# A change to a kernel

A Trainium2 kernel in raw Bass. Each change is traced through the code before it is run; then its result is given, and at the end why.

## The inputs

From the reference program:

~~~python
kernel_name = 'mk_decoder_preln_d2_seqx_r8_1857c7'
~~~

The reference program's inputs, by name, type and shape:

~~~text
x: float32 [16, 128, 128]
ctx_1024: float32 [16, 128, 128]
mask_1x1xSxS2_ik0: int32 [1, 1, 128, 128]
L0_attn_Wq: float32 [4, 128, 128]
L0_attn_bq: float32 [4, 128]
L0_attn_Wk: float32 [4, 128, 128]
L0_attn_bk: float32 [4, 128]
L0_attn_Wv: float32 [4, 128, 128]
L0_attn_bv: float32 [4, 128]
L0_attn_Wo: float32 [4, 128, 128]
L0_attn_bo: float32 [4, 128]
L0_attn_W1: float32 [4, 128, 512]
L0_attn_b1: float32 [4, 512]
L0_attn_W2: float32 [4, 512, 128]
L0_attn_b2: float32 [4, 128]
L0_attn_ln1_s: float32 [4, 128]
L0_attn_ln1_b: float32 [4, 128]
L0_attn_ln2_s: float32 [4, 128]
L0_attn_ln2_b: float32 [4, 128]
L0_attn_lnf_s: float32 [128]
L0_attn_lnf_b: float32 [128]
L0_xattn_Wq: float32 [128, 128]
L0_xattn_bq: float32 [128]
L0_xattn_Wk: float32 [128, 128]
L0_xattn_bk: float32 [128]
L0_xattn_Wv: float32 [128, 128]
L0_xattn_bv: float32 [128]
L0_xattn_Wo: float32 [128, 128]
L0_xattn_bo: float32 [128]
L0_ffn_w1: float32 [512, 128]
L0_ffn_conv_w: float32 [512, 1, 3]
L0_ffn_conv_b: float32 [512]
L0_ffn_w2: float32 [128, 512]
L1_attn_w_qkv_w: float32 [384, 128]
L1_attn_w_qkv_b: float32 [384]
L1_attn_w_out_w: float32 [128, 128]
L1_attn_w_out_b: float32 [128]
L1_xattn_wqg: float32 [128]
L1_xattn_bqg: float32 [128]
L1_xattn_wkg: float32 [128]
L1_xattn_bkg: float32 [128]
L1_xattn_wvg: float32 [128]
L1_xattn_bvg: float32 [128]
L1_xattn_wql: float32 [128]
L1_xattn_bql: float32 [128]
L1_xattn_wkl: float32 [128]
L1_xattn_bkl: float32 [128]
L1_xattn_wvl: float32 [128]
L1_xattn_bvl: float32 [128]
L1_xattn_wp: float32 [128]
L1_xattn_bp: float32 [128]
L1_ffn_Wg: float32 [8, 128, 512]
L1_ffn_Wu: float32 [8, 128, 512]
L1_ffn_Wd: float32 [8, 512, 128]
~~~

## The kernel

This version passes the check below. Parts that the changes do not touch are left out, as marked.

~~~python
from contextlib import ExitStack
import numpy as np
import concourse.bass as bass
from concourse import mybir
F32 = mybir.dt.float32
BF16 = mybir.dt.bfloat16
I32 = mybir.dt.int32
ALU = mybir.AluOpType
ACT = mybir.ActivationFunctionType
AX = mybir.AxisListType
P = 128
NSEQ = 16
SLOTS = 2
G = 4
HALVES = NSEQ // (SLOTS * G)
W = G * P
L = 4
H, DH = 16, 8
FH = 512
CH = FH // P
EH, ED = 4, 32
NEXP = 8
TOPK = 64
ROUNDS = TOPK // 8
EPS = 1e-5
EPS_ATTN = 1e-6
RSQRT_DH = float(1.0 / np.sqrt(np.float32(DH)))
MAGIC = 12582912.0
NEG = -1e9 * float(np.sqrt(DH))
TAKEN = -3.0e38
FAR = float(2 ** 100)
NEAR = 16
TSTEPS = 8
VA = DH + 2
LN_IN, LN_A, LN_F, LN_B, LN_C, LN_D, LN_E, LN_M = 0, 1, 2 * L + 1, 2 * L + 2, 2 * L + 3, 2 * L + 4, 2 * L + 5, 2 * L + 6
NLN = 2 * L + 7
TR_A, TR_B, TR_D, TR_M = 0, 2 * L, 2 * L + 1, 2 * L + 2
NTR = 2 * L + 3
NB = SLOTS * G
def decoder(nc, x, ctx, mask, aw, acolA, acolB, arow, w2a, bw, bcol, brow, cw, cconv, dw, dcol, drow,
            erow, ecol, mg, mu, md, ident_d, const_d, pos_d, out):
    stack = ExitStack()
    with stack:
        def sb(name, shape, dt=F32):
            return stack.enter_context(nc.sbuf_tensor(name, shape, dt))
        def sem(name):
            return stack.enter_context(nc.semaphore(name))
        def sems(name):
            return [sem(f"{name}{s}") for s in range(SLOTS)]
        def sbs(name, shape, dt=F32):
            return [sb(f"{name}{s}", shape, dt) for s in range(SLOTS)]
        psum = stack.enter_context(nc.psum_tensor("psum", [P, 8, 512], F32))
        def bank(k, n=1):
            return psum[:, k:k + n, :].rearrange("p a c -> p (a c)")
        def bank4(k):
            return psum[:, k, :].rearrange("p (b c) -> p b c", b=G)
# ... lines 57 to 111 left out
        kvs = sbs("kvs", [P, G, P + H])
        den = sbs("den", [P, G, H])
        at = sbs("at", [P, G, P])
        atT = hT
        vaug = sbs("vaug", [P, G, H, VA])
        hqb = [qe[s][:, 0:W // 2].bitcast(BF16).rearrange("p (b c) -> p b c", b=G) for s in range(SLOTS)]
        hqT = [qe[s][:, W // 2:W].bitcast(BF16) for s in range(SLOTS)]
        amax = sbs("amax", [P, G])
        asc = sbs("asc", [P, G])
        deq = sbs("deq", [P, G])
        rsb = [t[:, :, :].rearrange("p b c -> p (b c)") for t in ke]
        cbuf = sbs("cbuf", [P, G, P + 2])
        yT = kk
        kblk = [sb(f"kblk{i}", [P, 4, P]) for i in range(2)]
        S = [sb(f"S{i}", [P, H, P]) for i in range(3)]
        Wk = [sb(f"Wk{i}", [P, H, P]) for i in range(2)]
        far = [sb(f"far{i}", [P, H, P], BF16) for i in range(2)]
        wc_raw = far[0][:, :, :].rearrange("p h k -> p (h k)").bitcast(F32).rearrange("p (a c) -> p a c", a=2)
        cnt, dist, above, ngr, fmul, fadd, okd, okh, theta = ([sb(f"{n}{i}", [P, H]) for i in range(2)] for n in (
            "cnt", "dist", "above", "ngr", "fmul", "fadd", "okd", "okh", "theta"))
        near = sb("near", [P, H, NEAR])
        hit = [sb(f"hit{i}", [P, H, NEAR]) for i in range(2)]
        same = sb("same", [P, H, NEAR])
        picked = sb("picked", [P, H])
        okq = [sb(f"okq{i}", [P, 4]) for i in range(2)]
        bad = [sb(f"bad{i}", [1, 5], I32) for i in range(2)]
        settled_f = [sb(f"settled_f{i}", [1, 1]) for i in range(2)]
        ksum = sbs("ksum", [P, G])
        kmean = sbs("kmean", [P, G, H])
        tmean = sbs("tmean", [P, G, H])
        E = [sb(f"E{i}", [P, H, P]) for i in range(2)]
        PT = [t[:, :, :].rearrange("p c t -> p (c t)").rearrange("p (h k) -> p h k", h=H) for t in big]
        q2b = [t[:, :, :].rearrange("p h k -> p (h k)")[:, 0:G * FH // 2].bitcast(BF16).rearrange("p (b c) -> p b c", b=G) for t in E]
        q2T = [t[:, :, :].rearrange("p h k -> p (h k)")[:, 0:G * FH // 2].bitcast(BF16).rearrange("p (c t) -> p c t", c=CH) for t in PT]
        smax = [sb(f"smax{i}", [P, H]) for i in range(2)]
# ... lines 147 to 149 left out
        seT = sbs("seT", [P, 2 * G, ED])
        ablk = [Wk[0][:, 2 * G * s:2 * G * (s + 1), :] for s in range(SLOTS)]
        sg = qe
        consts_in, attw_in, cw_in, ew_in = sem("consts_in"), sem("attw_in"), sem("cw_in"), sem("ew_in")
        preset = sem("preset")
        x_in, ctx_in, xin_used, ctx_used = sems("x_in"), sems("ctx_in"), sems("xin_used"), sems("ctx_used")
        x_upd, ln_stats, ln_var, ln_veps, ln_rstd, ln_h = (sem(n) for n in ("x_upd", "ln_stats", "ln_var", "ln_veps", "ln_rstd", "ln_h"))
        hT_mm, hT_done = sem("hT_mm"), sem("hT_done")
        wqkv_in, wo_in, w1_in, w2_in, rowf_in = sem("wqkv_in"), sem("wo_in"), sem("w1_in"), sem("w2_in"), sem("rowf_in")
        q_mm, kv_mm, kvs_mm, lin_mm, atT_mm, wo_mm, w1_mm, w2_mm = (sem(n) for n in ("q_mm", "kv_mm", "kvs_mm", "lin_mm", "atT_mm", "wo_mm", "w1_mm", "w2_mm"))
        q_exp, q_relu, q_pos, k_raw, v_raw, k_exp, k_relu, k_pos = (sem(n) for n in ("q_exp", "q_relu", "q_pos", "k_raw", "v_raw", "k_exp", "k_relu", "k_pos"))
        kv_sum, den_eps, den_inv, lin_done, atT_done, xbo_done, xb2_done, hid_done = (sem(n) for n in ("kv_sum", "den_eps", "den_inv", "lin_done", "atT_done", "xbo_done", "xb2_done", "hid_done"))
        f_scaled = sems("f_scaled")
        ctxT_mm, ctxT_done = sem("ctxT_mm"), sem("ctxT_done")
        pq_mm, pk_mm, pv_mm, pq_done, pk_done, pv_done = (sem(n) for n in ("pq_mm", "pk_mm", "pv_mm", "pq_done", "pk_done", "pv_done"))
        xba_done = sems("xba_done")
        kblk_done, s_mm, s_out, m_done, sub_done, exp_done, prob_done = (sem(n) for n in ("kblk_done", "s_mm", "s_out", "m_done", "sub_done", "exp_done", "prob_done"))
        pt_mm, pt_done, o_mm, z_done, o_done = (sem(n) for n in ("pt_mm", "pt_done", "o_mm", "z_done", "o_done"))
        ksum_done, kmean_done, tmean_mm, tmean_done = (sem(n) for n in ("ksum_done", "kmean_done", "tmean_mm", "tmean_done"))
        t_side, far_done, z_mul, z_ready, t_step, ok_done, bad_mm, bad_done = (sem(n) for n in ("t_side", "far_done", "z_mul", "z_ready", "t_step", "ok_done", "bad_mm", "bad_done"))
        oT_mm, oT_done, ao_mm = sem("oT_mm"), sem("oT_done"), sem("ao_mm")
        wq_sem = sem("wq_step")
        wsum_mm, wq_done = sem("wsum_mm"), sem("wq_done")
        c_step = sems("c_step")
        c_q1, c_q1T_mm, c_q1T, c_diag, c_rs_mm, c_rs, c_f1_mm, c_deq, c_tap1, c_conv, c_yT_mm, c_silu = (sem(n) for n in (
            "c_q1", "c_q1T_mm", "c_q1T", "c_diag", "c_rs_mm", "c_rs", "c_f1_mm", "c_deq", "c_tap1", "c_conv", "c_yT_mm", "c_silu"))
        f_conv, s_preset = sem("f_conv"), sem("s_preset")
        c_q2, c_q2T_mm, c_q2T, c_f2_mm = sem("c_q2"), sem("c_q2T_mm"), sem("c_q2T"), sem("c_f2_mm")
        e_mul, e_qk, e_v, e_step = sems("e_mul"), sems("e_qk"), sems("e_v"), sems("e_step")
        e_s_mm, e_sub, e_exp, e_blk, e_o_mm, e_out, e_xb = (sem(n) for n in ("e_s_mm", "e_sub", "e_exp", "e_blk", "e_o_mm", "e_out", "e_xb"))
        wexp_in = [sem("wexp0_in"), sem("wexp1_in")]
        gu_mm, silu_done, hu_done, d_mm, y_mm, y_copy, yT_mm = sem("gu_mm"), sem("silu_done"), sem("hu_done"), sem("d_mm"), sem("y_mm"), sem("y_copy"), sem("yT_mm")
        stored = sem("stored")
        met_pool, met_dve, met_sp = sem("met_pool"), sem("met_dve"), sem("met_sp")
        def nth(s, n):
            return n * SLOTS + (s - (SLOTS - 1))
        def met(eng):
            eng.sem_inc({nc.gpsimd: met_pool, nc.vector: met_dve, nc.sync: met_sp}[eng], 1)
        block = stack.enter_context(nc.Block())
        SL = range(SLOTS)
# ... lines 190 to 197 left out
            def load_x(s, first):
                sp.dma_start(xin[s][:, :, :], xv[:, bass.ds(first, G), :]).then_inc(x_in[s], 16)
            def load_ctx(s, first):
                sp.dma_start(ctxt[s][:, :, :], cv[:, bass.ds(first, G), :]).then_inc(ctx_in[s], 16)
            def layer(t, l):
                return t[bass.ds(l, 1)].rearrange("o p c -> (o p) c")
            def row(l, a, b):
                return arow[bass.ds(l, 1), a * P:b * P].to_broadcast([P, (b - a) * P])
            def load_qkv(l):
                sp.dma_start(wqkv[:, :], layer(aw, l)[:, 0:3 * P]).then_inc(wqkv_in, 16)
                sp.dma_start(colA[:, :], layer(acolA, l)).then_inc(wqkv_in, 16)
                sp.dma_start(rowkv[:, :], row(l, 0, 2)).then_inc(wqkv_in, 16)
            def load_out(l):
                sp.dma_start(wo[:, :], layer(aw, l)[:, 3 * P:4 * P]).then_inc(wo_in, 16)
                sp.dma_start(rowo[:, :], row(l, 2, 3)).then_inc(wo_in, 16)
            def load_up(l):
                sp.dma_start(w1[:, :], layer(aw, l)[:, 4 * P:8 * P]).then_inc(w1_in, 16)
                sp.dma_start(colB[:, :], layer(acolB, l)).then_inc(w1_in, 16)
            def load_down(l):
                sp.dma_start(w2[:, :, :].rearrange("p a c -> p (a c)"), layer(w2a, l)).then_inc(w2_in, 16)
                sp.dma_start(row2[:, :], row(l, 3, 4)).then_inc(w2_in, 16)
            def load_expert(k, e):
                sp.dma_start(wg[k][:, :], layer(mg, e)).then_inc(wexp_in[k], 16)
                sp.dma_start(wu[k][:, :], layer(mu, e)).then_inc(wexp_in[k], 16)
                sp.dma_start(wd[k][:, :, :].rearrange("p a c -> p (a c)"), layer(md, e)).then_inc(wexp_in[k], 16)
# ... lines 223 to 262 left out
        def _(pool):
# ... lines 264 to 281 left out
            def ln_rsqrt(s, n):
                pool.wait_ge(ln_var, nth(s, n + 1))
                met(pool)
                pool.tensor_scalar(veps[s][:, :], mv[s][:, :, 1], EPS, None, ALU.add).then_inc(ln_veps, 1)
                pool.wait_ge(ln_veps, nth(s, n + 1))
                pool.tensor_tensor(rstd[s][:, :], veps[s][:, :], neg_half[:, :], ALU.pow).then_inc(ln_rstd, 1)
            def bc(row):
                return row.unsqueeze(1).to_broadcast([P, G, P])
            def core(off, hf, att):
                def spread(b):
                    s, c = b // G, b % G
                    if c == 0:
                        pool.wait_ge(pk_done, nth(s, hf * 2 + att + 1))
                    if b >= 2:
                        pool.wait_ge(s_mm, hf * (2 * NB) + (off + b - 1))
                    pool.tensor_tensor(kblk[b % 2][:, :, :],
                                       kT[s][:, c * P:(c + 1) * P].unsqueeze(1).to_broadcast([P, 4, P]),
                                       head_in_quad.unsqueeze(2).to_broadcast([P, 4, P]), ALU.mult).then_inc(kblk_done, 1)
                def candidates(b):
                    t = b % 2
                    n = hf * NB + b
                    pool.wait_ge(t_side, (hf * NB + b) * 4 + 3)
                    if b >= 2:
                        pool.wait_ge(prob_done, n - 1)
                    pool.tensor_tensor(Wk[t][:, :, :], S[b % 3][:, :, :], ngr[t][:, :].unsqueeze(2).to_broadcast([P, H, P]), ALU.mult).then_inc(z_mul, 1)
                    pool.wait_ge(z_mul, n + 1)
                    pool.wait_ge(far_done, n + 1)
                    pool.tensor_tensor(Wk[t][:, :, :], Wk[t][:, :, :], far[t][:, :, :], ALU.subtract).then_inc(z_ready, 1)
                for b in range(2):
                    spread(b)
                if att == 1:
                    candidates(0)
                for b in range(NB):
                    pool.wait_ge(m_done, hf * (2 * NB) + (off + b + 1))
                    if b >= 2:
                        pool.wait_ge(pt_mm, hf * (8 * NB) + 4 * (off + b - 1))
                    pool.tensor_tensor(E[b % 2][:, :, :], S[b % 3][:, :, :],
                                       smax[b % 2][:, :].unsqueeze(2).to_broadcast([P, H, P]), ALU.subtract).then_inc(sub_done, 1)
                    if b + 2 < NB:
                        spread(b + 2)
                    if att == 1 and b + 1 < NB:
                        candidates(b + 1)
            with pool.Fori(0, HALVES) as hf:
                n0 = hf * NLN
                for s in SL:
                    ln_rsqrt(s, n0 + LN_IN)
                with pool.Fori(0, L) as l:
                    i = hf * L + l
                    for s in SL:
                        ln_rsqrt(s, n0 + l * 2 + LN_A)
                    for s in SL:
                        pool.wait_ge(k_raw, nth(s, i + 1))
                        met(pool)
                        pool.tensor_scalar(kp[s][:, :, :], kk[s][:, :, :], 0.0, None, ALU.max).then_inc(k_relu, 1)
                    pool.wait_ge(wo_in, i * 32 + 32)
                    for s in SL:
# ... lines 338 to 377 left out
                for s in SL:
                    pool.wait_ge(e_step[s], hf * 5 + 5)
                    pool.tensor_tensor(ablk[s][:, :, :].rearrange("p a (q e) -> p a q e", q=EH),
                                       seT[s][:, :, :].unsqueeze(2).to_broadcast([P, 2 * G, EH, ED]),
                                       quad_of.unsqueeze(1).unsqueeze(3).to_broadcast([P, 2 * G, EH, ED]), ALU.mult).then_inc(e_blk, 1)
                for s in SL:
                    ln_rsqrt(s, n0 + LN_M)
        @block.scalar
        def _(act):
            def hT_copy(s, m, k, scale=None, bias=None):
                act.wait_ge(hT_mm, nth(s, m + 1))
                if scale is None:
                    act.copy(hT[s][:, :], bank(k)).then_inc(hT_done, 1)
                else:
                    act.activation(hT[s][:, :], bank(k), ACT.Identity, bias=bias, scale=scale).then_inc(hT_done, 1)
            def copy_probs(off, hf, a):
                for g in range(4):
                    act.wait_ge(pt_mm, hf * (8 * NB) + 4 * (off + a) + g + 1)
                    if g == 0 and a >= 2:
                        act.wait_ge(o_mm, hf * (2 * NB) + (off + a - 1))
                    act.copy(PT[a % 2][:, 4 * g:4 * g + 4, :].rearrange("p h k -> p (h k)"), bank(4 + g % 2)).then_inc(pt_done, 1)
            def exponentials(off, hf, a):
                act.wait_ge(sub_done, hf * (2 * NB) + (off + a + 1))
                act.activation(E[a % 2][:, :, :], E[a % 2][:, :, :], ACT.Exp, scale=RSQRT_DH).then_inc(exp_done, 1)
            def core_cross(hf):
                for b in range(NB + 2):
                    if 1 <= b <= NB:
                        exponentials(0, hf, b - 1)
                    if b >= 2:
                        copy_probs(0, hf, b - 2)
            def core_topk(hf):
                def scores_out(b):
                    act.wait_ge(s_mm, hf * (2 * NB) + (NB + b + 1))
                    if b >= 3:
                        act.wait_ge(prob_done, hf * NB + (b - 2))
                    act.copy(S[b % 3][:, :, :].rearrange("p h k -> p (h k)"), bank(0, 4)).then_inc(s_out, 1)
                scores_out(0)
                for b in range(NB + 2):
                    if b >= 2:
                        copy_probs(NB, hf, b - 2)
                    if 1 <= b <= NB:
                        exponentials(NB, hf, b - 1)
                    if b < NB:
                        act.wait_ge(t_side, hf * (4 * NB) + 4 * (b + 1))
                        for hd in range(H):
                            ins = act.activation(far[b % 2][:, hd, :], far[b % 2][:, hd, :], ACT.Identity,
                                                 bias=fadd[b % 2][:, hd:hd + 1], scale=fmul[b % 2][:, hd:hd + 1])
                        ins.then_inc(far_done, 1)
                    if b + 1 < NB:
                        scores_out(b + 1)
            act.wait_ge(preset, 1)
            with act.Fori(0, HALVES) as hf:
                with act.Fori(0, L) as l:
                    i = hf * L + l
                    m = hf * NTR + l * 2
                    act.wait_ge(wqkv_in, i * 48 + 48)
                    for s in SL:
                        hT_copy(s, m, 4 * s, colA[:, 0:1], colA[:, 1:2])
                    for s in SL:
                        act.wait_ge(q_mm, nth(s, i + 1))
                        act.activation(qe[s][:, :], bank(4 * s + 1), ACT.Exp, bias=colA[:, 2:3]).then_inc(q_exp, 1)
                        act.wait_ge(k_raw, nth(s, i + 1))
                        act.activation(ke[s][:, :, :], kk[s][:, :, :], ACT.Exp).then_inc(k_exp, 1)
                    for s in SL:
                        act.wait_ge(atT_mm, nth(s, i + 1))
                        act.copy(atT[s][:, :], bank(4 * s)).then_inc(atT_done, 1)
# ... lines 444 to 520 left out
        def _(pe):
            def transposes(dst, src, eye, last_sem):
                for b in range(G):
                    mm = pe.transpose(dst[:, b * P:(b + 1) * P], src[:, b, :], eye)
                mm.then_inc(last_sem, 1)
            def hT_tr(s, n, k):
                pe.wait_ge(ln_h, nth(s, n + 1))
                transposes(bank(k), h[s], ident[:, :], hT_mm)
            def project(att, hf):
                w = watt[att]
                for s in SL:
                    pe.wait_ge(hT_done, nth(s, hf * NTR + ((TR_B, TR_D)[att] + 1)))
                    kvT = ctxT[s] if att == 0 else hT[s]
                    pe.matmul(bank(4 * s + 2), w[:, P:2 * P], kvT[:, :], start=True, stop=True).then_inc(pk_mm, 1)
                    pe.matmul(bank(4 * s + 1), w[:, 0:P], hT[s][:, :], start=True, stop=True).then_inc(pq_mm, 1)
                    for b in range(G):
                        mm = pe.matmul(bank4(4 * s + 3)[:, b, :], kvT[:, b * P:(b + 1) * P], w[:, 2 * P:3 * P], start=True, stop=True)
                    mm.then_inc(pv_mm, 1)
            def mean_scores(hf):
                for s in SL:
                    pe.wait_ge(pq_done, nth(s, hf * 2 + 2))
                    pe.wait_ge(kmean_done, nth(s, hf + 1))
                    for b in range(G):
                        mm = pe.matmul(bank(4 * s + 1)[:, b * H:(b + 1) * H], qT[s][:, b * P:(b + 1) * P], kmean[s][:, b, :], start=True, stop=True)
                    mm.then_inc(tmean_mm, 1)
            def core(off, hf, att):
                probs = exp_done if att == 0 else prob_done
                nprobs = hf * NB if att == 1 else hf * (2 * NB)
                pe.wait_ge(pv_done, nth(SLOTS - 1, hf * 2 + att + 1))
                pe.wait_ge(pq_done, nth(SLOTS - 1, hf * 2 + att + 1))
                if att == 1:
                    pe.wait_ge(tmean_done, nth(SLOTS - 1, hf + 1))
                def scores(b):
                    s, c = b // G, b % G
                    n = hf * (2 * NB) + (off + b)
                    pe.wait_ge(kblk_done, n + 1)
                    if b >= 1:
                        pe.wait_ge(s_out, n)
                    for q in range(4):
                        mm = pe.matmul(bank(q), qT[s][32 * q:32 * q + 32, c * P:(c + 1) * P],
                                       kblk[b % 2][32 * q:32 * q + 32, :, :].rearrange("p h k -> p (h k)"), start=True, stop=True)
                    mm.then_inc(s_mm, 1)
                def outputs(a):
                    s, c = a // G, a % G
                    n = hf * (2 * NB) + (off + a)
                    pe.wait_ge(probs, nprobs + ((off if att == 0 else 0) + a + 1))
                    for g in range(4):
                        if a >= 1 or g >= 2:
                            pe.wait_ge(pt_done, n * 4 + (g - 1))
                        for j in range(4):
                            mm = pe.transpose(bank(4 + g % 2)[:, j * P:(j + 1) * P], E[a % 2][:, 4 * g + j, :], ident[:, :])
                        mm.then_inc(pt_mm, 1)
                    pe.wait_ge(pt_done, n * 4 + 4)
                    if a >= 2:
                        pe.wait_ge(o_done, n - 1)
                    for hd in range(H):
                        mm = pe.matmul(bank(6 + a % 2)[:, hd * VA:(hd + 1) * VA], PT[a % 2][:, hd, :], vaug[s][:, c, hd, :], start=True, stop=True)
                    mm.then_inc(o_mm, 1)
                def settled_rows(b):
                    pe.wait_ge(ok_done, hf * NB + (b + 1))
                    pe.matmul(bank(6 + b % 2)[:, 200:204], ones[:, :], okq[b % 2][:, :], start=True, stop=True).then_inc(bad_mm, 1)
                scores(0)
                for b in range(NB + 2):
                    if b >= 2:
                        outputs(b - 2)
                    if b + 1 < NB:
                        scores(b + 1)
                    if att == 1 and 1 <= b <= NB:
                        settled_rows(b - 1)
                for s in SL:
                    pe.wait_ge(o_done, hf * (2 * NB) + (off + G * (s + 1)))
                    transposes(bank(s), at[s], ident[:, :], oT_mm)
                for s in SL:
                    pe.wait_ge(oT_done, nth(s, hf * 2 + att + 1))
                    for b in range(G):
                        mm = pe.matmul(bank4(2 + s)[:, b, :], atT[s][:, b * P:(b + 1) * P], watt[att][:, 3 * P:4 * P], start=True, stop=True)
                    mm.then_inc(ao_mm, 1)
            pe.wait_ge(consts_in, 64)
            pe.wait_ge(preset, 1)
            pe.wait_ge(wq_sem, 2)
            pe.matmul(bank(7)[:, 0:2], ones[:, :], wsum[:, :], start=True, stop=True).then_inc(wsum_mm, 1)
            with pe.Fori(0, HALVES) as hf:
                n0 = hf * NLN
                with pe.Fori(0, L) as l:
# ... lines 605 to 747 left out
        def _(dve):
            def layer_norm(s, n, src=None):
                src = xs[s] if src is None else src
                for b in range(G):
                    ins = dve.bn_stats(stats[s][:, b, :], src[:, b, :])
                ins.then_inc(ln_stats, 1)
                dve.wait_ge(ln_stats, nth(s, n + 1))
                met(dve)
                for b in range(G):
                    ins = dve.bn_aggr(mv[s][:, b, :], stats[s][:, b, :])
                ins.then_inc(ln_var, 1)
            def normalize(s, n, src=None):
                src = xs[s] if src is None else src
                dve.wait_ge(ln_rstd, nth(s, n + 1))
                for b in range(G):
                    ins = dve.tensor_scalar(h[s][:, b, :], src[:, b, :], mv[s][:, b, 0:1], rstd[s][:, b:b + 1], ALU.subtract, ALU.mult)
                ins.then_inc(ln_h, 1)
            def ln(n):
                for s in SL:
                    dve.wait_ge(x_upd, nth(s, n))
                    layer_norm(s, n)
                for s in SL:
                    normalize(s, n)
            def values(att, hf):
                for s in SL:
                    dve.wait_ge(pv_mm, nth(s, hf * 2 + att + 1))
                    for b in range(G):
                        ins = dve.tensor_tensor(vaug[s][:, b, :, 0:DH], bank4(4 * s + 3)[:, b, :].rearrange("p (h d) -> p h d", h=H),
                                                ratt[att][:, 0:P].rearrange("p (h d) -> p h d", h=H), ALU.add)
                    ins.then_inc(pv_done, 1)
            def head_outputs(off, hf, a):
                n = hf * (2 * NB) + (off + a)
                dve.wait_ge(o_mm, n + 1)
                o = bank(6 + a % 2)[:, 0:H * VA].rearrange("p (h d) -> p h d", h=H)
                dve.reciprocal(zden[a % 2][:, :], o[:, :, DH]).then_inc(z_done, 1)
                dve.wait_ge(z_done, n + 1)
                dve.tensor_tensor(at[a // G][:, a % G, :].rearrange("p (h d) -> p h d", h=H), o[:, :, 0:DH],
                                  zden[a % 2][:, :].unsqueeze(2).to_broadcast([P, H, DH]), ALU.mult).then_inc(o_done, 1)
            def above_mean(hf, b):
                t, s, c = b % 2, b // G, b % G
# ... lines 788 to 791 left out
                for hd in range(H):
                    ins = dve.tensor_scalar(far[t][:, hd, :], S[b % 3][:, hd, :], tmean[s][:, c, hd:hd + 1], 0.0, ALU.is_ge, ALU.add,
                                            accum_out=cnt[t][:, hd:hd + 1])
                ins.then_inc(t_side, 1)
                dve.wait_ge(t_side, k + 1)
                dve.tensor_scalar(above[t][:, :], cnt[t][:, :], float(TOPK), None, ALU.is_ge)
                dve.tensor_scalar(okd[t][:, :], cnt[t][:, :], -1.0, TOPK - 0.5, ALU.mult, ALU.add)
                dve.tensor_scalar(dist[t][:, :], cnt[t][:, :], TOPK - 0.5, None, ALU.subtract).then_inc(t_side, 1)
                dve.wait_ge(t_side, k + 2)
                dve.tensor_tensor(dist[t][:, :], dist[t][:, :], okd[t][:, :], ALU.max)
                dve.tensor_scalar(ngr[t][:, :], above[t][:, :], -2.0, 1.0, ALU.mult, ALU.add)
                dve.tensor_scalar(fmul[t][:, :], above[t][:, :], -2.0 * FAR, FAR, ALU.mult, ALU.add)
                dve.tensor_scalar(fadd[t][:, :], above[t][:, :], FAR, None, ALU.mult).then_inc(t_side, 1)
                dve.wait_ge(t_side, k + 3)
                dve.tensor_scalar(okd[t][:, :], dist[t][:, :], NEAR - 1.0, None, ALU.is_le)
                dve.tensor_tensor(hit[t][:, :, :], half_count.unsqueeze(1).to_broadcast([P, H, NEAR]),
                                  dist[t][:, :].unsqueeze(2).to_broadcast([P, H, NEAR]), ALU.is_equal).then_inc(t_side, 1)
            def short_way(hf, b):
                t = b % 2
                k = (hf * NB + b) * TSTEPS
                dve.wait_ge(z_ready, hf * NB + (b + 1))
                met(dve)
                for hd in range(H):
                    ins = dve.max(near[:, hd, 0:8], Wk[t][:, hd, :])
                ins.then_inc(t_step, 1)
                dve.wait_ge(t_step, k + 1)
                met(dve)
                for hd in range(H):
                    ins = dve.match_replace(Wk[t][:, hd, :], near[:, hd, 0:8], Wk[t][:, hd, :], TAKEN)
                ins.then_inc(t_step, 1)
                dve.wait_ge(t_step, k + 2)
                met(dve)
                for hd in range(H):
                    ins = dve.max(near[:, hd, 8:16], Wk[t][:, hd, :])
                ins.then_inc(t_step, 1)
                dve.wait_ge(t_step, k + 3)
                dve.tensor_tensor(same[:, :, :], hit[t][:, :, :], near[:, :, :], ALU.mult).then_inc(t_step, 1)
                dve.wait_ge(t_step, k + 4)
                dve.tensor_reduce(picked[:, :], same[:, :, :], AX.X, ALU.add).then_inc(t_step, 1)
                dve.wait_ge(t_step, k + 5)
                dve.tensor_tensor(theta[t][:, :], picked[:, :], ngr[t][:, :], ALU.mult)
                dve.tensor_tensor(same[:, :, :], near[:, :, :], picked[:, :].unsqueeze(2).to_broadcast([P, H, NEAR]), ALU.is_equal).then_inc(t_step, 1)
                dve.wait_ge(t_step, k + 6)
                dve.tensor_reduce(okh[t][:, :], same[:, :, :], AX.X, ALU.add).then_inc(t_step, 1)
                dve.wait_ge(t_step, k + 7)
                dve.scalar_tensor_tensor(okh[t][:, :], okh[t][:, :], 1.0, okd[t][:, :], ALU.is_equal, ALU.mult).then_inc(t_step, 1)
                dve.wait_ge(t_step, k + 8)
                dve.tensor_reduce(okq[t][:, :], okh[t][:, :].rearrange("p (q j) -> p q j", j=4), AX.X, ALU.add).then_inc(ok_done, 1)
            def long_way(b, q):
                t = b % 2
                heads = range(4 * q, 4 * q + 4)
                dve.drain()
                for r in range(ROUNDS):
                    src = S[b % 3] if r == 0 else Wk[t]
                    for hd in heads:
                        dve.max(near[:, hd, 0:8], src[:, hd, :])
                    dve.drain()
                    for hd in heads:
                        dve.match_replace(Wk[t][:, hd, :], near[:, hd, 0:8], src[:, hd, :], TAKEN)
                    dve.drain()
                for hd in heads:
                    dve.scalar_tensor_tensor(E[b % 2][:, hd, :], Wk[t][:, hd, :], TAKEN, E[b % 2][:, hd, :], ALU.is_equal, ALU.mult)
            def keep_from_theta(b, heads):
                for hd in heads:
                    dve.scalar_tensor_tensor(E[b % 2][:, hd, :], S[b % 3][:, hd, :], theta[b % 2][:, hd:hd + 1], E[b % 2][:, hd, :], ALU.is_ge, ALU.mult)
            def weights(hf, b):
                t = b % 2
                n = hf * NB + b
                dve.wait_ge(bad_mm, n + 1)
                dve.tensor_scalar(bad[t][0:1, 0:4], bank(6 + t)[0:1, 200:204], -1.0, float(4 * P), ALU.mult, ALU.add)
                dve.tensor_reduce(settled_f[t][0:1, 0:1], bank(6 + t)[0:1, 200:204], AX.X, ALU.add).then_inc(bad_done, 1)
                dve.wait_ge(bad_done, n * 2 + 1)
                dve.tensor_scalar(bad[t][0:1, 4:5], settled_f[t][0:1, 0:1], 1.0, None, ALU.mult).then_inc(bad_done, 1)
                dve.wait_ge(exp_done, hf * (2 * NB) + (NB + b + 1))
                dve.wait_ge(bad_done, n * 2 + 2)
                met(dve)
                settled = dve.value_load(bad[t][0:1, 4:5], min_val=0, max_val=H * P)
                with dve.If(settled < H * P):
                    for q in range(4):
                        unsettled = dve.value_load(bad[t][0:1, q:q + 1], min_val=0, max_val=4 * P)
                        with dve.If(unsettled > 0):
                            long_way(b, q)
                        with dve.Else():
                            keep_from_theta(b, range(4 * q, 4 * q + 4))
                with dve.Else():
                    keep_from_theta(b, range(H))
                dve.drain()
                dve.sem_inc(prob_done, 1)
            def residual(att, hf, n):
                for s in SL:
                    dve.wait_ge(ao_mm, nth(s, hf * 2 + att + 1))
                    dve.wait_ge(xba_done[s], hf * 3 + (1, 3)[att])
                    dve.tensor_tensor(xs[s][:, :, :], bank4(2 + s), xb[s][:, :, :], ALU.add).then_inc(x_upd, 1)
            def act_scales(s, n):
                dve.wait_ge(c_step[s], n + 1)
                dve.tensor_scalar(amax[s][:, :], amax[s][:, :], 1e-5, None, ALU.max).then_inc(c_step[s], 1)
                dve.wait_ge(c_step[s], n + 2)
                dve.reciprocal(asc[s][:, :], amax[s][:, :]).then_inc(c_step[s], 1)
                dve.wait_ge(c_step[s], n + 3)
                dve.tensor_scalar(asc[s][:, :], asc[s][:, :], 127.0, None, ALU.mult).then_inc(c_step[s], 1)
            dve.wait_ge(consts_in, 64)
            dve.wait_ge(preset, 1)
            dve.tensor_copy(identb[:, :], ident[:, :])
# ... lines 895 to 904 left out
            dve.wait_ge(wq_sem, 6)
            dve.tensor_scalar(wc_raw[:, :, :], wc_raw[:, :, :], MAGIC, 1.0, ALU.subtract, ALU.min).then_inc(wq_sem, 1)
            dve.wait_ge(wq_sem, 7)
            dve.tensor_scalar(wcq[:, :, :], wc_raw[:, :, :], -1.0, None, ALU.max).then_inc(wq_done, 1)
            dve.wait_ge(rowf_in, 16)
            dve.wait_ge(attw_in, 16 * 6)
            dve.wait_ge(ew_in, 32)
            with dve.Fori(0, HALVES) as hf:
# ... lines 913 to 921 left out
                with dve.Fori(0, L) as l:
# ... lines 923 to 925 left out
                    for s in SL:
                        dve.wait_ge(kv_mm, nth(s, i + 1))
                        kv = bank(4 * s + 2, 2).rearrange("p (b c) -> p b c", b=G)
                        dve.tensor_tensor(kk[s][:, :, :], kv[:, :, 0:P], rowkv[:, 0:P].unsqueeze(1).to_broadcast([P, G, P]), ALU.add).then_inc(k_raw, 1)
                        dve.tensor_tensor(vv[s][:, :, 0:P], kv[:, :, P:2 * P], rowkv[:, P:2 * P].unsqueeze(1).to_broadcast([P, G, P]), ALU.add).then_inc(v_raw, 1)
                        dve.wait_ge(q_exp, nth(s, i + 1))
                        dve.tensor_scalar(qT[s][:, :], bank(4 * s + 1), colA[:, 2:3], 0.0, ALU.add, ALU.max).then_inc(q_relu, 1)
# ... lines 933 to 938 left out
                    for s in SL:
# ... lines 940 to 942 left out
                        dve.tensor_tensor(kvs[s][:, :, P:P + H], kv[:, :, P:P + 1].to_broadcast([P, G, H]),
                                          head_of.unsqueeze(1).to_broadcast([P, G, H]), ALU.mult).then_inc(kv_sum, 1)
                    for s in SL:
                        dve.wait_ge(lin_mm, nth(s, i + 1))
                        o = bank(4 * s + 2, 2).rearrange("p (b c) -> p b c", b=G)
                        dve.tensor_scalar(den[s][:, :, :], o[:, :, P:P + H], EPS_ATTN, None, ALU.add).then_inc(den_eps, 1)
                        dve.wait_ge(den_eps, nth(s, i + 1))
                        dve.reciprocal(den[s][:, :, :], den[s][:, :, :]).then_inc(den_inv, 1)
                        dve.wait_ge(den_inv, nth(s, i + 1))
                        dve.tensor_tensor(at[s][:, :, :].rearrange("p b (h d) -> p b h d", h=H), o[:, :, 0:P].rearrange("p b (h d) -> p b h d", h=H),
                                          den[s][:, :, :].unsqueeze(3).to_broadcast([P, G, H, DH]), ALU.mult).then_inc(lin_done, 1)
                    for s in SL:
                        dve.wait_ge(wo_mm, nth(s, i + 1))
# ... lines 956 to 963 left out
                for s in SL:
                    dve.wait_ge(ln_h, nth(s, n0 + (LN_F + 1)))
                    dve.tensor_tensor(h[s][:, :, :], h[s][:, :, :], rowf[:, 0:P].unsqueeze(1).to_broadcast([P, G, P]), ALU.mult).then_inc(f_scaled[s], 1)
                    dve.wait_ge(f_scaled[s], hf * 2 + 1)
                    dve.tensor_tensor(h[s][:, :, :], h[s][:, :, :], rowf[:, P:2 * P].unsqueeze(1).to_broadcast([P, G, P]), ALU.add).then_inc(f_scaled[s], 1)
                    dve.wait_ge(f_scaled[s], hf * 2 + 2)
                    dve.tensor_tensor(xs[s][:, :, :], xin[s][:, :, :], h[s][:, :, :], ALU.add).then_inc(x_upd, 1)
# ... lines 971 to 976 left out
                for b in range(NB + 3):
                    if b < NB:
# ... lines 979 to 982 left out
                        if b >= 2:
                            dve.wait_ge(sub_done, n - 1)
                        met(dve)
                        dve.copy_predicated(S[b % 3][:, :, :], maskt[:, :].unsqueeze(1).to_broadcast([P, H, P]),
                                            bank(0, 4).rearrange("p (h k) -> p h k", h=H)).then_inc(s_out, 1)
                        dve.wait_ge(s_out, n + 1)
                        dve.tensor_reduce(smax[b % 2][:, :], S[b % 3][:, :, :], AX.X, ALU.max).then_inc(m_done, 1)
                    if b >= 3:
                        head_outputs(0, hf, b - 3)
# ... lines 992 to 994 left out
                for s in SL:
                    dve.wait_ge(ln_h, nth(s, n0 + (LN_C + 1)))
                    dve.tensor_reduce(amax[s][:, :], h[s][:, :, :], AX.X, ALU.max, apply_absolute_value=True).then_inc(c_step[s], 1)
                    act_scales(s, cs)
                    dve.tensor_scalar(deq[s][:, :], amax[s][:, :], 1.0 / 127.0, None, ALU.mult).then_inc(c_step[s], 1)
                    dve.wait_ge(c_step[s], cs + 5)
                    dve.tensor_tensor(yT[s][:, :, :], ident[:, :].unsqueeze(1).to_broadcast([P, G, P]),
                                      deq[s][:, :].unsqueeze(2).to_broadcast([P, G, P]), ALU.mult).then_inc(c_diag, 1)
                    for b in range(G):
                        ins = dve.tensor_scalar(h[s][:, b, :], h[s][:, b, :], asc[s][:, b:b + 1], MAGIC, ALU.mult, ALU.add)
                    ins.then_inc(c_step[s], 1)
                    dve.wait_ge(c_step[s], cs + 6)
                    dve.tensor_scalar(h[s][:, :, :], h[s][:, :, :], MAGIC, 127.0, ALU.subtract, ALU.min).then_inc(c_step[s], 1)
                    dve.wait_ge(c_step[s], cs + 7)
                    dve.tensor_scalar(hqb[s][:, :, :], h[s][:, :, :], -128.0, None, ALU.max).then_inc(c_q1, 1)
                for c in range(CH):
                    for s in SL:
# ... lines 1012 to 1022 left out
                for s in SL:
# ... lines 1024 to 1031 left out
                    dve.wait_ge(c_step[s], cs + 12)
                    dve.tensor_scalar(q2b[s][:, :, :], big[s][:, :, :], MAGIC, 127.0, ALU.subtract, ALU.min).then_inc(c_step[s], 1)
                    dve.wait_ge(c_step[s], cs + 13)
                    dve.tensor_scalar(q2b[s][:, :, :], q2b[s][:, :, :], -128.0, None, ALU.max).then_inc(c_q2, 1)
                for s in SL:
                    dve.wait_ge(c_f2_mm, nth(s, hf + 1))
# ... lines 1038 to 1042 left out
                for s in SL:
                    dve.wait_ge(pk_done, nth(s, hf * 2 + 2))
                    dve.tensor_reduce(ksum[s][:, :], kT[s][:, :].rearrange("p (b t) -> p b t", b=G), AX.X, ALU.add).then_inc(ksum_done, 1)
                    dve.wait_ge(ksum_done, nth(s, hf + 1))
                    dve.tensor_tensor(kmean[s][:, :, :], ksum[s][:, :].unsqueeze(2).to_broadcast([P, G, H]),
                                      head_of.unsqueeze(1).to_broadcast([P, G, H]), ALU.mult).then_inc(kmean_done, 1)
                for b in range(NB + 3):
                    if b < NB:
                        above_mean(hf, b)
                    if b >= 3:
                        head_outputs(NB, hf, b - 3)
                    if 1 <= b <= NB:
                        short_way(hf, b - 1)
                    if b < NB:
                        dve.wait_ge(s_out, hf * (2 * NB) + (NB + b + 1))
                        if b >= 2:
                            dve.wait_ge(sub_done, hf * (2 * NB) + (NB + b - 1))
                        dve.tensor_reduce(smax[b % 2][:, :], S[b % 3][:, :, :], AX.X, ALU.max).then_inc(m_done, 1)
                    if 1 <= b <= NB:
                        weights(hf, b - 1)
                residual(1, hf, n0 + LN_D)
                ln(n0 + LN_E)
                for s in SL:
                    e = hf * 5
                    sc = bank(4 + s)[:, 0:2 * G * ED].rearrange("p (a e) -> p a e", a=2 * G)
                    dve.wait_ge(e_s_mm, nth(s, hf + 1))
                    dve.tensor_reduce(sm[s][:, :], sc, AX.X, ALU.max).then_inc(e_step[s], 1)
                    dve.wait_ge(e_step[s], e + 1)
                    dve.tensor_tensor(se[s][:, :, :], sc, sm[s][:, :].unsqueeze(2).to_broadcast([P, 2 * G, ED]), ALU.subtract).then_inc(e_sub, 1)
                for s in SL:
                    e = hf * 5
                    dve.wait_ge(e_exp, nth(s, hf + 1))
                    dve.tensor_reduce(sm[s][:, :], se[s][:, :, :], AX.X, ALU.add).then_inc(e_step[s], 1)
                    dve.wait_ge(e_step[s], e + 2)
                    dve.reciprocal(sm[s][:, :], sm[s][:, :]).then_inc(e_step[s], 1)
                    dve.wait_ge(e_step[s], e + 3)
                    dve.tensor_tensor(se[s][:, :, :], se[s][:, :, :], sm[s][:, :].unsqueeze(2).to_broadcast([P, 2 * G, ED]), ALU.mult).then_inc(e_step[s], 1)
                    dve.wait_ge(e_step[s], e + 4)
                    dve.transpose(seT[s][:, :, :].rearrange("p a e -> p (a e)"), se[s][:, :, :].rearrange("p a e -> p (a e)")).then_inc(e_step[s], 1)
                for s in SL:
                    dve.wait_ge(e_o_mm, nth(s, hf + 1))
                    dve.scalar_tensor_tensor(h[s][:, :, :], bank4(s), 2.0, rowe[:, 8, :].unsqueeze(1).to_broadcast([P, G, P]), ALU.mult, ALU.mult).then_inc(e_out, 1)
                    dve.wait_ge(e_out, nth(s, hf + 1))
                    dve.wait_ge(e_xb, nth(s, hf + 1))
# ... lines 1087 to 1103 left out
def kernel(x, ctx_1024, mask_1x1xSxS2_ik0, **w):
    import concourse.bacc as _bacc
    from concourse.bass_utils import run_bass_kernel_spmd as _run
    def a(name):
        return np.asarray(w[name])
    def rows(*vs):
        return np.concatenate([np.asarray(v).reshape(1, -1) for v in vs], axis=1)
    def cols(*vs):
        return np.stack([np.asarray(v).reshape(-1) for v in vs], axis=1)
    def chunked(m):
        m = m.reshape(m.shape[:-2] + (CH, P, m.shape[-1]))
        return np.moveaxis(m, -3, -2).reshape(m.shape[:-3] + (P, CH * m.shape[-1]))
# ... lines 1116 to 1149 left out
    for name, v in ins.items():
        v = np.ascontiguousarray(v)
        arrays[f"in_{name}"] = v
        args.append(nc.dram_tensor(f"in_{name}", v.shape, mybir.dt.from_np(v.dtype), kind="ExternalInput").ap())
    out = nc.dram_tensor("out_x", (NSEQ, P, P), F32, kind="ExternalOutput").ap()
# ... lines 1155 to 1158 left out
~~~

## The check

Each version is built for the chip and then run in the instruction-level simulator with its race detector on. The run must end, and the outputs must be finite and agree with the reference within bounds. A version can fail by a data race, a semaphore race, a deadlock, NaN or inf, wrong values, a read of memory that it has not written, or a refusal by the build. The simulator fills memory that was never written with NaN and refuses most reads of bytes that still belong to an earlier tile.

## Change 1, to the kernel above

~~~diff
--- before.py
+++ after.py
@@ -124,6 +124,7 @@
         yT = kk
         kblk = [sb(f"kblk{i}", [P, 4, P]) for i in range(2)]
         S = [sb(f"S{i}", [P, H, P]) for i in range(3)]
+        keep = sb("keep", [P, H, P], BF16)
         Wk = [sb(f"Wk{i}", [P, H, P]) for i in range(2)]
         far = [sb(f"far{i}", [P, H, P], BF16) for i in range(2)]
         wc_raw = far[0][:, :, :].rearrange("p h k -> p (h k)").bitcast(F32).rearrange("p (a c) -> p a c", a=2)
@@ -166,7 +167,7 @@
         kblk_done, s_mm, s_out, m_done, sub_done, exp_done, prob_done = (sem(n) for n in ("kblk_done", "s_mm", "s_out", "m_done", "sub_done", "exp_done", "prob_done"))
         pt_mm, pt_done, o_mm, z_done, o_done = (sem(n) for n in ("pt_mm", "pt_done", "o_mm", "z_done", "o_done"))
         ksum_done, kmean_done, tmean_mm, tmean_done = (sem(n) for n in ("ksum_done", "kmean_done", "tmean_mm", "tmean_done"))
-        t_side, far_done, z_mul, z_ready, t_step, ok_done, bad_mm, bad_done = (sem(n) for n in ("t_side", "far_done", "z_mul", "z_ready", "t_step", "ok_done", "bad_mm", "bad_done"))
+        t_side, far_done, z_mul, z_ready, keep_ready, keep_done, t_step, ok_done, bad_mm, bad_done = (sem(n) for n in ("t_side", "far_done", "z_mul", "z_ready", "keep_ready", "keep_done", "t_step", "ok_done", "bad_mm", "bad_done"))
         oT_mm, oT_done, ao_mm = sem("oT_mm"), sem("oT_done"), sem("ao_mm")
         wq_sem = sem("wq_step")
         wsum_mm, wq_done = sem("wsum_mm"), sem("wq_done")
@@ -311,15 +312,27 @@
                     spread(b)
                 if att == 1:
                     candidates(0)
-                for b in range(NB):
-                    pool.wait_ge(m_done, hf * (2 * NB) + (off + b + 1))
-                    if b >= 2:
-                        pool.wait_ge(pt_mm, hf * (8 * NB) + 4 * (off + b - 1))
-                    pool.tensor_tensor(E[b % 2][:, :, :], S[b % 3][:, :, :],
-                                       smax[b % 2][:, :].unsqueeze(2).to_broadcast([P, H, P]), ALU.subtract).then_inc(sub_done, 1)
-                    if b + 2 < NB:
+                for b in range(NB + att):
+                    if b + 2 < NB and att == 1:
                         spread(b + 2)
-                    if att == 1 and b + 1 < NB:
+                    if b >= 1 and att == 1:
+                        pool.wait_ge(ok_done, hf * NB + b)
+                        pool.tensor_tensor(keep[:, :, :], S[(b - 1) % 3][:, :, :],
+                                           theta[(b - 1) % 2][:, :].unsqueeze(2).to_broadcast([P, H, P]), ALU.is_ge).then_inc(keep_ready, 1)
+                    if b < NB:
+                        pool.wait_ge(m_done, hf * (2 * NB) + (off + b + 1))
+                        if b >= 2:
+                            pool.wait_ge(pt_mm, hf * (8 * NB) + 4 * (off + b - 1))
+                        pool.tensor_tensor(E[b % 2][:, :, :], S[b % 3][:, :, :],
+                                           smax[b % 2][:, :].unsqueeze(2).to_broadcast([P, H, P]), ALU.subtract).then_inc(sub_done, 1)
+                    if b + 2 < NB and att == 0:
+                        spread(b + 2)
+                    if b >= 1 and att == 1:
+                        pool.wait_ge(keep_ready, hf * NB + b)
+                        pool.wait_ge(keep_done, hf * NB + b)
+                        pool.wait_ge(exp_done, hf * (2 * NB) + (NB + b))
+                        pool.tensor_tensor(E[(b - 1) % 2][:, :, :], E[(b - 1) % 2][:, :, :], keep[:, :, :], ALU.mult).then_inc(prob_done, 1)
+                    if b + 1 < NB and att == 1:
                         candidates(b + 1)
             with pool.Fori(0, HALVES) as hf:
                 n0 = hf * NLN
@@ -413,8 +426,6 @@
                     act.copy(S[b % 3][:, :, :].rearrange("p h k -> p (h k)"), bank(0, 4)).then_inc(s_out, 1)
                 scores_out(0)
                 for b in range(NB + 2):
-                    if b >= 2:
-                        copy_probs(NB, hf, b - 2)
                     if 1 <= b <= NB:
                         exponentials(NB, hf, b - 1)
                     if b < NB:
@@ -425,6 +436,8 @@
                         ins.then_inc(far_done, 1)
                     if b + 1 < NB:
                         scores_out(b + 1)
+                    if b >= 2:
+                        copy_probs(NB, hf, b - 2)
             act.wait_ge(preset, 1)
             with act.Fori(0, HALVES) as hf:
                 with act.Fori(0, L) as l:
@@ -581,9 +594,11 @@
                     pe.matmul(bank(6 + b % 2)[:, 200:204], ones[:, :], okq[b % 2][:, :], start=True, stop=True).then_inc(bad_mm, 1)
                 scores(0)
                 for b in range(NB + 2):
+                    if b + 1 < NB and att == 1:
+                        scores(b + 1)
                     if b >= 2:
                         outputs(b - 2)
-                    if b + 1 < NB:
+                    if b + 1 < NB and att == 0:
                         scores(b + 1)
                     if att == 1 and 1 <= b <= NB:
                         settled_rows(b - 1)
@@ -850,11 +865,8 @@
                         dve.match_replace(Wk[t][:, hd, :], near[:, hd, 0:8], src[:, hd, :], TAKEN)
                     dve.drain()
                 for hd in heads:
-                    dve.scalar_tensor_tensor(E[b % 2][:, hd, :], Wk[t][:, hd, :], TAKEN, E[b % 2][:, hd, :], ALU.is_equal, ALU.mult)
-            def keep_from_theta(b, heads):
-                for hd in heads:
-                    dve.scalar_tensor_tensor(E[b % 2][:, hd, :], S[b % 3][:, hd, :], theta[b % 2][:, hd:hd + 1], E[b % 2][:, hd, :], ALU.is_ge, ALU.mult)
-            def weights(hf, b):
+                    dve.tensor_scalar(keep[:, hd, :], Wk[t][:, hd, :], TAKEN, None, ALU.is_equal)
+            def unsettled_rows(hf, b):
                 t = b % 2
                 n = hf * NB + b
                 dve.wait_ge(bad_mm, n + 1)
@@ -862,21 +874,17 @@
                 dve.tensor_reduce(settled_f[t][0:1, 0:1], bank(6 + t)[0:1, 200:204], AX.X, ALU.add).then_inc(bad_done, 1)
                 dve.wait_ge(bad_done, n * 2 + 1)
                 dve.tensor_scalar(bad[t][0:1, 4:5], settled_f[t][0:1, 0:1], 1.0, None, ALU.mult).then_inc(bad_done, 1)
-                dve.wait_ge(exp_done, hf * (2 * NB) + (NB + b + 1))
                 dve.wait_ge(bad_done, n * 2 + 2)
                 met(dve)
                 settled = dve.value_load(bad[t][0:1, 4:5], min_val=0, max_val=H * P)
                 with dve.If(settled < H * P):
+                    dve.wait_ge(keep_ready, n + 1)
                     for q in range(4):
                         unsettled = dve.value_load(bad[t][0:1, q:q + 1], min_val=0, max_val=4 * P)
                         with dve.If(unsettled > 0):
                             long_way(b, q)
-                        with dve.Else():
-                            keep_from_theta(b, range(4 * q, 4 * q + 4))
-                with dve.Else():
-                    keep_from_theta(b, range(H))
-                dve.drain()
-                dve.sem_inc(prob_done, 1)
+                    dve.drain()
+                dve.sem_inc(keep_done, 1)
             def residual(att, hf, n):
                 for s in SL:
                     dve.wait_ge(ao_mm, nth(s, hf * 2 + att + 1))
@@ -1059,7 +1067,7 @@
                             dve.wait_ge(sub_done, hf * (2 * NB) + (NB + b - 1))
                         dve.tensor_reduce(smax[b % 2][:, :], S[b % 3][:, :, :], AX.X, ALU.max).then_inc(m_done, 1)
                     if 1 <= b <= NB:
-                        weights(hf, b - 1)
+                        unsettled_rows(hf, b - 1)
                 residual(1, hf, n0 + LN_D)
                 ln(n0 + LN_E)
                 for s in SL:
~~~

### Trace

1. Hunks in the diff's order.
- Adds `keep`, [128, 16, 128] BF16 in SBUF, 4096 bytes per partition, one copy.
- Adds semaphores `keep_ready` and `keep_done`.
- Pool `core`: for att 1 the loop has NB + 1 = 9 trips, `spread(b + 2)` moves to the front, a comparison writes `keep`, and a multiply by `keep` increments `prob_done`. For att 0 the order stays sub, then spread.
- Scalar `core_topk`: `copy_probs` moves to the end of each trip.
- PE `core`: for att 1 `scores(b + 1)` goes ahead of `outputs(b - 2)`.
- DVE: `long_way` writes `keep` instead of E; `keep_from_theta` goes; `weights` becomes `unsettled_rows`, which drops the `exp_done` wait and increments `keep_done`.
- The DVE call is renamed.

2. Space and names. 4 KiB of growth is small, and the total cannot be formed because the allocation lines are partly left out. The printed semaphores come to about 140 of the 256 on the core, of which some are reserved, so two more likely fit. The names are created before their uses.

3. Operand legality. `pool.tensor_tensor(keep[:, :, :], S[(b - 1) % 3]..., theta..., ALU.is_ge)` has F32 SBUF inputs and a BF16 SBUF output; no PSUM operand reaches Pool. The multiply has F32 and BF16 inputs, the mix that `candidates` already uses with `far`. The Trainium skill does not list comparison ops per engine. 0 and 1 are exact in BF16.

4. Values. Formerly E was multiplied by S >= theta, or by Wk == TAKEN for an unsettled quad. Now Pool fills `keep` for all 16 heads, and `long_way` overwrites four heads of an unsettled quad only. Does the overwrite land after the fill? `dve.wait_ge(keep_ready, n + 1)` stands in the outer If, ahead of any `long_way`. Does the multiply see it? A drain precedes `sem_inc(keep_done, 1)`, and the multiply waits `keep_done >= hf*8 + b`. The product is the same.

5. Is `keep_done` safe without a drain when all rows are settled? Nothing then writes `keep` on DVE. The PSUM reads of `bank(6 + t)` finished before `wait_ge(bad_done, n * 2 + 2)`. PE overwrites that bank in `outputs(b)`, which waits for `prob_done`, which follows `keep_done`. The chain replaces the old one.

6. Theta. DVE writes theta[t] at step 6 and waits `t_step` k + 6 before `ok_done`; Pool waits `ok_done >= hf*8 + b` for block b - 1. For b = 1 that is 1, from `short_way(0)`. Can theta[0] be rewritten for block 2 while Pool compares block 0? `short_way(2)` waits `z_ready` 3, from `candidates(2)` at Pool trip 1, after `prob_done >= 1`, the multiply of block 0, which itself waited `keep_ready`. Ordered.

7. S reuse. `scores_out(b)` waits `prob_done >= b - 2`, block b - 3. With b = 3 it needs the multiply of block 0, which follows the comparison reading S[0], the sub on S[0] (through `exp_done`) and any `long_way` (through `keep_done`). Ordered.

8. Single `keep`. Comparison of block b - 1 against the multiply of block b - 2 reading `keep`: for Pool trips 2 to 7, `candidates(b)` at the end of the prior trip waits `prob_done >= b - 1`, just that multiply. At trip 8 `candidates(8)` does not exist, so the comparison of block 7 follows the multiply of block 6 with only `ok_done >= 8` between. Does that read race the write? Both are Pool instructions over the same partitions. The skill's GPSIMD page says consecutive Pool instructions are no barrier between cores, but each core takes its own 16 partitions in turn, so on the chip core k likely writes its share of `keep` only after its own share of the multiply; whether the race detector credits that is open. The write-after-write is closed by the `keep_ready` wait. A DVE rewrite of `keep` for block 7 waits for `keep_ready` 8, later than that multiply on the same cores.

9. E. Sub of block b writes E[b % 2] after `pt_mm` 4(8 + b - 1), all transposes of block b - 2, themselves after that block's multiply. The exponential waits `sub_done`, the multiply waits `exp_done >= 8 + b`, and PE waits `prob_done`. No DVE access to E remains in this stage. DVE later writes E through `q2b` in the next half, after PE has read it and `ao_mm` has been waited.

10. Wk. `candidates(b + 1)` rewrites Wk[(b + 1) % 2] after `prob_done >= b`, so block b - 1 has its `keep_done` and its long way is over. The comparison itself never reads Wk.

11. Deadlock, first trips of half 0. Pool: spread 0 and 1, then `candidates(0)` waits `far_done` 1. PE `scores(0)`, Act `scores_out(0)`, DVE `above_mean(0)` (partly left out, not guessed at), Act far 0, then `z_ready` 1. Pool trip 0: `spread(2)` needs `s_mm` 1; sub 0 needs `m_done` 1, from DVE trip 0; `candidates(1)` needs `far_done` 2. Act trip 0 does `scores_out(1)`, fed by PE `scores(1)` with `kblk_done` 2; Act trip 1 then does exponential 0 and far 1. It closes.

12. Middle trip b = 4. PE: `scores(5)` needs `spread(5)` from Pool trip 3 and `s_out` of block 4. `outputs(2)` needs `prob_done` 3 from Pool trip 3, and Act's `copy_probs(2)` at the end of Act trip 4, behind `scores_out(5)`, which needs `scores(5)` already issued ahead and `prob_done` 3. This matches the two reorderings. `settled_rows(3)` needs `ok_done` 4 at DVE trip 4, whose `head_outputs(1)` needs `outputs(1)` from PE trip 3. Pool: compare 3 needs `ok_done` 4; sub 4 needs `m_done` 5 and `pt_mm` of block 2; multiply 3 needs `keep_done` 4 after `settled_rows(3)` and exponential 3 at Act trip 4. DVE waits for `sub_done` of block 2 only. Each of these dependencies points backward or earlier in the trip.

13. Last trips. Pool trip 8 compares and multiplies block 7: `ok_done` 8 and `keep_done` 8 come from DVE trip 8, `exp_done` from Act trip 8. PE trip 9 runs `outputs(7)` with `prob_done` 8; Act trip 9 copies. Totals are 8 per half for `keep_ready`, `keep_done` and `prob_done`, which agrees with `hf * NB`.

14. Semaphore sources. `prob_done` is now incremented by Pool only, `keep_ready` by Pool only, `keep_done` by DVE only. A threshold is met by one engine's ordered increments. The `keep_ready` wait in the If has no `met(dve)` after it, unlike the one before the first `value_load`; the following load reads `bad`, already ordered by the earlier `bad_done` wait, and the writes to `keep` come behind the wait on the same sequencer and after a drain.

15. PSUM. Banks 0 to 3 are rewritten by `scores(b + 1)` only after `s_out` of block b. The closing transposes into banks 0 and 1 come after `outputs(7)`. Bank 6 + b % 2 for `settled_rows` follows `head_outputs` of two blocks before, by DVE order before `ok_done`.

16. Weighing. No fault is met first. The riskiest access is the write of `keep` at Pool trip 8, which rests on same-core order alone; behind it stand the unseen space total and `is_ge` on Pool. The version is expected to pass.

Verdict before the run: it passes the check (chance of passing: 77 in 100).

### Result

The version was refused by the build.

~~~text
AssertionError: tensor_tensor on nc.gpsimd: is_ge with in0 dt.float32, in1 dt.float32 and out dt.bfloat16 has no Pool-engine datapath: with a floating-point out the Pool engine runs only pow, or add, subtract and mult on floating-point inputs (neuron-cc: NCC_IBIR766 "the Pool engine only supports pow/add/subtract/mult for float TensorTensor", or NCC_IXCG966 / NCC_IXCG083 when in0 is a 32- or 64-bit integer); use nc.vector.tensor_tensor
  line 1163, in kernel: decoder(nc, *args, out)
  line 263, in decoder: @block.gpsimd
  line 373, in _: core(NB, hf, 1)
  line 320, in core: pool.tensor_tensor(keep[:, :, :], S[(b - 1) % 3][:, :, :],
~~~

## Trying a fix

The build refuses the `keep` comparison in Pool `core`: `tensor_tensor` with `is_ge`, `in0` and `in1` float32 and a bfloat16 output. For a float output Pool's `tensor_tensor` has only `pow`, or `add`, `subtract` and `mult` on float inputs. Change 1 added this line; step 3 accepted it by dtype and memory alone. The call reached is `core(NB, hf, 1)`. The new multiply into E and the printed Pool products and subtractions use allowed ops.

As a `tensor_tensor`, the comparison needs an engine that has it. DVE already runs comparisons, makes `theta`, and corrects `keep` in `long_way`, so `unsettled_rows` is the nearest place. The multiply stays on Pool. A repair must also guard the single `keep`: block b's comparison has to follow Pool's multiply of block b - 1, which is `prob_done >= n`. DVE must then increment `keep_ready`, for which Pool already waits.

~~~diff
--- before.py
+++ after.py
@@ -316,8 +316,4 @@
                     if b + 2 < NB and att == 1:
                         spread(b + 2)
-                    if b >= 1 and att == 1:
-                        pool.wait_ge(ok_done, hf * NB + b)
-                        pool.tensor_tensor(keep[:, :, :], S[(b - 1) % 3][:, :, :],
-                                           theta[(b - 1) % 2][:, :].unsqueeze(2).to_broadcast([P, H, P]), ALU.is_ge).then_inc(keep_ready, 1)
                     if b < NB:
                         pool.wait_ge(m_done, hf * (2 * NB) + (off + b + 1))
@@ -870,4 +866,8 @@
                 t = b % 2
                 n = hf * NB + b
+                if b >= 1:
+                    dve.wait_ge(prob_done, n)
+                dve.tensor_tensor(keep[:, :, :], S[b % 3][:, :, :],
+                                  theta[t][:, :].unsqueeze(2).to_broadcast([P, H, P]), ALU.is_ge).then_inc(keep_ready, 1)
                 dve.wait_ge(bad_mm, n + 1)
                 dve.tensor_scalar(bad[t][0:1, 0:4], bank(6 + t)[0:1, 200:204], -1.0, float(4 * P), ALU.mult, ALU.add)
@@ -876,8 +876,8 @@
                 dve.tensor_scalar(bad[t][0:1, 4:5], settled_f[t][0:1, 0:1], 1.0, None, ALU.mult).then_inc(bad_done, 1)
                 dve.wait_ge(bad_done, n * 2 + 2)
+                dve.wait_ge(keep_ready, n + 1)
                 met(dve)
                 settled = dve.value_load(bad[t][0:1, 4:5], min_val=0, max_val=H * P)
                 with dve.If(settled < H * P):
-                    dve.wait_ge(keep_ready, n + 1)
                     for q in range(4):
                         unsettled = dve.value_load(bad[t][0:1, q:q + 1], min_val=0, max_val=4 * P)
~~~

No comparison remains on Pool. `theta` is ready through `t_step` k + 6, and `keep_ready` orders the fill before `long_way` and before Pool's multiply. The new `prob_done` wait cannot close a cycle: Pool's multiply of block b - 1 needs `m_done` of block b and `keep_done` of block b - 1, both given by DVE earlier. Counts stay 8 per half. What remains is the unseen space total and a hidden fault in the reordered stages, so passing is likely but not certain. Chance of passing: 80 in 100.

The patched version passed the check.

The run confirms that the build accepts the comparison on DVE and that the rest passes; nothing was run on a chip. The patch cures the fault. It gives up the comparison on Pool and adds a DVE wait for Pool's previous multiply; a second `keep` might relax it. "DVE must then increment `keep_ready`" is too strong: with the `keep_ready` waits removed, a `dve.drain()` before every `keep_done` would order the fill too. Moving the `keep_ready` wait out of the If was not tested alone.

## Why change 1 failed

The deciding rule comes from the build's message: for a `tensor_tensor` with a float output, Pool has no comparison. The assertion fires while `core` is traced, before any semaphore or loop order matters. Before the change the comparison was on DVE, inside `keep_from_theta`, as `dve.scalar_tensor_tensor` with `ALU.is_ge`, fused with the multiply of E. Of the two `tensor_tensor` calls that change 1 put on Pool in its place, only the multiply is an operation that Pool can take over in that form.

On a chip. The build refuses this version, so no program exists and nothing reaches a chip.

The trace in hindsight. Step 3 went wrong. It checked dtypes and the absence of PSUM, said that comparison ops are not listed per engine, and moved on as if that made `ALU.is_ge` legal. The engine table on the Trainium skill's page "Trainium Architecture — The Big Picture" names compare among VectorE's elementwise work. The step compared the new multiply with `candidates`, but named no printed precedent for the comparison.

The printed code gave a warning. Every `pool.tensor_tensor` printed in the starting kernel uses `ALU.pow`, `ALU.mult` or `ALU.subtract`. The printed comparisons `is_ge`, `is_equal` and `is_le` all stand under `dve`. That pattern alone does not prove the rule, but it marked `is_ge` as the first printed use of its kind on Pool. Step 16 named `is_ge` on Pool only as a leftover worry, behind an ordering case, although a refusal by the build would come first. Its "No fault is met first" and the expected pass were therefore wrong.

The ordering steps found no second fault, and the run of the patched version showed none. That run does not test step 8's same-core argument for the write of `keep`, since DVE now fills `keep` behind `prob_done`. The reorderings of PE, Scalar and Pool in steps 11 to 13 ran as the change made them, apart from the comparison that left Pool.

To carry over. When a change moves an elementwise op to the Pool engine, check the ALU operation itself against its input and output dtypes: by this message a `tensor_tensor` with a float output takes only pow, or add, subtract and mult on float inputs. An op that no other Pool `tensor_tensor` in the kernel uses is an open question until a rule settles it.
